# A change to a kernel

A Trainium2 kernel in Tile for eight cores. Each change is traced through the code before it is run; then its result is given, and at the end why.

## The reference

~~~python
import numpy as np
import jax
import jax.numpy as jnp
def _softmax(x, axis=-1):
    return jax.nn.softmax(x, axis=axis)
def _gelu(x):
    return jax.nn.gelu(x, approximate=True)
def _silu(x):
    return jax.nn.silu(x)
def _sigmoid(x):
    return jax.nn.sigmoid(x)
def _layernorm(x, axis=-1, eps=1e-05):
    m = jnp.mean(x, axis=axis, keepdims=True)
    v = jnp.var(x, axis=axis, keepdims=True)
    return (x - m) / jnp.sqrt(v + eps)
def _scatter_add(tgt, idx, src, axis=0):
    return tgt.at[idx].add(src)
def _segment_sum(src, seg, n):
    return jax.ops.segment_sum(src, seg, n)
kernel_name = 'mk_adaln_d1_jaxref_r8_c58ec4'
def setup_float32(seed: int=0):
    np.random.seed(seed)
    _w = jnp.asarray
    def _L0_attn_setup():
        import jax, jax.numpy as jnp
        import numpy as np
        N_HEADS = 16
        HIDDEN = 128
        HEAD_DIM = 64
        BSZ = 4
        SEQ = 128
        SCALE = HEAD_DIM ** (-0.5)
        key = jax.random.key(0)
        k_x, k_q, k_k, k_v, k_o = jax.random.split(key, 5)
        s = HIDDEN ** (-0.5)
        return {'x': jax.random.normal(k_x, (BSZ, SEQ, HIDDEN), dtype=jnp.float32), 'wq': jax.random.normal(k_q, (N_HEADS * HEAD_DIM, HIDDEN), dtype=jnp.float32) * s, 'wk': jax.random.normal(k_k, (N_HEADS * HEAD_DIM, HIDDEN), dtype=jnp.float32) * s, 'wv': jax.random.normal(k_v, (N_HEADS * HEAD_DIM, HIDDEN), dtype=jnp.float32) * s, 'wo': jax.random.normal(k_o, (HIDDEN, N_HEADS * HEAD_DIM), dtype=jnp.float32) * s}
    _L0_attn_in = _L0_attn_setup()
    def _L0_ffn_setup():
        import jax, jax.numpy as jnp
        import numpy as np
        B, T, C = (2, 128, 128)
        H = 512
        E_R, E_S, K = (8, 2, 2)
        def _rmsnorm(x, g):
            eps = jnp.finfo(x.dtype).eps
            return x * jax.lax.rsqrt(jnp.mean(x * x, axis=-1, keepdims=True) + eps) * g
        def _experts_mlp(x, g, W1, b1, W2, b2):
            xn = _rmsnorm(x, g)
            h = jnp.einsum('btc,ech->bteh', xn, W1) + b1
            h = jax.nn.gelu(h, approximate=False)
            return jnp.einsum('bteh,ehc->btec', h, W2) + b2
        key = jax.random.key(0)
        ks = jax.random.split(key, 12)
        s = 0.02
        return {'u': jax.random.normal(ks[0], (B, T, C), dtype=jnp.float32), 'g_shared': jnp.ones((C,), jnp.float32), 'W1_s': jax.random.normal(ks[1], (E_S, C, H), jnp.float32) * s, 'b1_s': jax.random.normal(ks[2], (E_S, H), jnp.float32) * s, 'W2_s': jax.random.normal(ks[3], (E_S, H, C), jnp.float32) * s, 'b2_s': jax.random.normal(ks[4], (E_S, C), jnp.float32) * s, 'g_routed': jnp.ones((C,), jnp.float32), 'W1_r': jax.random.normal(ks[5], (E_R, C, H), jnp.float32) * s, 'b1_r': jax.random.normal(ks[6], (E_R, H), jnp.float32) * s, 'W2_r': jax.random.normal(ks[7], (E_R, H, C), jnp.float32) * s, 'b2_r': jax.random.normal(ks[8], (E_R, C), jnp.float32) * s, 'centroids': jax.random.normal(ks[9], (C, E_R), jnp.float32) * s}
    _L0_ffn_in = _L0_ffn_setup()
    _L0_c = _w((lambda *s: np.random.randn(*s).astype(np.float32) * 0.05)(8, 128))
    _L0_wmod = _w((lambda *s: np.random.randn(*s).astype(np.float32) * 0.05)(128, 6 * 128) * 128 ** (-0.5))
    _d = {'L0_attn_x': _L0_attn_in['x'], 'L0_attn_wq': _L0_attn_in['wq'], 'L0_attn_wk': _L0_attn_in['wk'], 'L0_attn_wv': _L0_attn_in['wv'], 'L0_attn_wo': _L0_attn_in['wo'], 'L0_ffn_g_shared': _L0_ffn_in['g_shared'], 'L0_ffn_W1_s': _L0_ffn_in['W1_s'], 'L0_ffn_b1_s': _L0_ffn_in['b1_s'], 'L0_ffn_W2_s': _L0_ffn_in['W2_s'], 'L0_ffn_b2_s': _L0_ffn_in['b2_s'], 'L0_ffn_g_routed': _L0_ffn_in['g_routed'], 'L0_ffn_W1_r': _L0_ffn_in['W1_r'], 'L0_ffn_b1_r': _L0_ffn_in['b1_r'], 'L0_ffn_W2_r': _L0_ffn_in['W2_r'], 'L0_ffn_b2_r': _L0_ffn_in['b2_r'], 'L0_ffn_centroids': _L0_ffn_in['centroids'], 'L0_c': _L0_c, 'L0_wmod': _L0_wmod}
    _x0 = _d['L0_attn_x']
    _d['L0_attn_x'] = jax.random.normal(jax.random.fold_in(jax.random.key(0), 1), (8, 512, 128), dtype=_x0.dtype)
    del _x0
    return _d
def reference_float32(L0_attn_x, L0_attn_wq, L0_attn_wk, L0_attn_wv, L0_attn_wo, L0_ffn_g_shared, L0_ffn_W1_s, L0_ffn_b1_s, L0_ffn_W2_s, L0_ffn_b2_s, L0_ffn_g_routed, L0_ffn_W1_r, L0_ffn_b1_r, L0_ffn_W2_r, L0_ffn_b2_r, L0_ffn_centroids, L0_c, L0_wmod):
    def _L0_attn_ref(x, wq, wk, wv, wo):
        import jax, jax.numpy as jnp
        import numpy as np
        N_HEADS = 16
        HIDDEN = 128
        HEAD_DIM = 64
        BSZ = 4
        SEQ = 128
        SCALE = HEAD_DIM ** (-0.5)
        bsz, seqlen, _ = x.shape
        xq = jnp.einsum('bsh,oh->bso', x, wq)
        xk = jnp.einsum('bsh,oh->bso', x, wk)
        xv = jnp.einsum('bsh,oh->bso', x, wv)
        xq = xq.reshape(bsz, N_HEADS, seqlen, HEAD_DIM)
        xk = xk.reshape(bsz, N_HEADS, seqlen, HEAD_DIM)
        xv = xv.reshape(bsz, N_HEADS, seqlen, HEAD_DIM)
        scores = jnp.einsum('bhid,bhjd->bhij', xq, xk) * SCALE
        scores = jax.nn.softmax(scores, axis=-1)
        out = jnp.einsum('bhij,bhjd->bhid', scores, xv)
        out = out.reshape(bsz, seqlen, N_HEADS * HEAD_DIM)
        return jnp.einsum('bso,ho->bsh', out, wo)
    def _L0_ffn_ref(u, g_shared, W1_s, b1_s, W2_s, b2_s, g_routed, W1_r, b1_r, W2_r, b2_r, centroids):
        import jax, jax.numpy as jnp
        import numpy as np
        B, T, C = (2, 128, 128)
        H = 512
        E_R, E_S, K = (8, 2, 2)
        def _rmsnorm(x, g):
            eps = jnp.finfo(x.dtype).eps
            return x * jax.lax.rsqrt(jnp.mean(x * x, axis=-1, keepdims=True) + eps) * g
        def _experts_mlp(x, g, W1, b1, W2, b2):
            xn = _rmsnorm(x, g)
            h = jnp.einsum('btc,ech->bteh', xn, W1) + b1
            h = jax.nn.gelu(h, approximate=False)
            return jnp.einsum('bteh,ehc->btec', h, W2) + b2
        h_s = _experts_mlp(u, g_shared, W1_s, b1_s, W2_s, b2_s).sum(axis=-2)
        scores = jax.nn.sigmoid(u @ centroids)
        gpk, i_topk = jax.lax.top_k(scores, K)
        gk = gpk / scores.sum(axis=-1, keepdims=True)
        routed_all = _experts_mlp(u, g_routed, W1_r, b1_r, W2_r, b2_r)
        routed_topk = jnp.take_along_axis(routed_all, i_topk[..., None], axis=2)
        h_r = (gk[..., None] * routed_topk).sum(axis=-2)
        return u + h_s + h_r
    x = L0_attn_x
    mod = (_silu(L0_c) @ L0_wmod).reshape(L0_c.shape[0], 6, 1, -1)
    sa, ca, ga, sb, cb, gb = (mod[:, 0], mod[:, 1], mod[:, 2], mod[:, 3], mod[:, 4], mod[:, 5])
    ga = (2 * (ga >= 0) - 1) * jnp.maximum(jnp.abs(ga), 0.25)
    gb = (2 * (gb >= 0) - 1) * jnp.maximum(jnp.abs(gb), 0.25)
    h = _layernorm(x, axis=-1) * (1 + ca) + sa
    x = x + ga * _L0_attn_ref(h, L0_attn_wq, L0_attn_wk, L0_attn_wv, L0_attn_wo)
    h = _layernorm(x, axis=-1) * (1 + cb) + sb
    x = x + gb * _L0_ffn_ref(h, L0_ffn_g_shared, L0_ffn_W1_s, L0_ffn_b1_s, L0_ffn_W2_s, L0_ffn_b2_s, L0_ffn_g_routed, L0_ffn_W1_r, L0_ffn_b1_r, L0_ffn_W2_r, L0_ffn_b2_r, L0_ffn_centroids)
    return x
_drawn_inputs = setup_float32
def setup_float32(seed=0):
    import zlib
    import numpy as np
    out = dict(_drawn_inputs(seed))
    spreads = {'L0_ffn_g_shared': (1.0, 0.6), 'L0_ffn_g_routed': (1.0, 0.6)}
    factors = {'L0_ffn_W1_s': 2.922,
     'L0_ffn_b1_s': 8.0,
     'L0_ffn_W2_s': 2.837,
     'L0_ffn_b2_s': 8.0,
     'L0_ffn_W1_r': 8.0,
     'L0_ffn_b1_r': 8.0,
     'L0_ffn_W2_r': 8.0,
     'L0_ffn_b2_r': 44.843,
     'L0_ffn_centroids': 8.0}
    for name, (base, spread) in spreads.items():
        noise = np.random.default_rng([zlib.crc32(name.encode()), seed]).standard_normal(out[name].shape)
        drawn = base * np.exp(spread * noise) if base else spread * noise
        out[name] = jnp.asarray(drawn.astype(out[name].dtype))
    for name, factor in factors.items():
        out[name] = (out[name] * factor).astype(out[name].dtype)
    return out
def setup_inputs():
    return {k: jnp.asarray(v).astype(jnp.bfloat16) for k, v in setup_float32(0).items()}
def reference(**inputs):
    out = reference_float32(**{k: v.astype(jnp.float32) for k, v in inputs.items()})
    return jax.tree.map(lambda v: v.astype(jnp.bfloat16), out)
~~~

## The kernel

This version passes the check below.

~~~python
from contextlib import ExitStack
from concourse import mybir, bass
import concourse.tile as tile
from concourse.masks import make_identity
AF = mybir.ActivationFunctionType
ALU = mybir.AluOpType
BF = mybir.dt.bfloat16
F32 = mybir.dt.float32
ET = mybir.EngineType
SHIFT = -40.0
PSUM = bass.MemoryType.PSUM
def input_shard_spec():
    b = ("core_a", "core_b", "hbm")
    return {"L0_attn_x": (b, None, None), "L0_c": (b, None)}
def bc(ap, shape):
    return ap.broadcast_to(shape)
def kernel(tc, ins, outs):
    nc = tc.nc
    out = outs[0]
    V, A, G, T = nc.vector, nc.scalar, nc.gpsimd, nc.tensor
    with ExitStack() as es:
        cp = es.enter_context(tc.tile_pool(name="const", bufs=1))
        wp = es.enter_context(tc.tile_pool(name="work", bufs=2))
        es.enter_context(tc.manual_schedule(engines={ET.PE, ET.Activation, ET.DVE, ET.Pool}))
        xin = ins["L0_attn_x"]
        X0 = cp.tile([128, 128], BF, name="X0")
        X1 = cp.tile([128, 3, 128], BF, name="X1")
        col = cp.tile([128, 3], BF, name="col")
        W3 = [cp.tile([128, 8, 128], BF, name=f"W{i}") for i in range(3)]
        wmA = cp.tile([128, 256], BF, name="wmA")
        wmB = cp.tile([128, 512], BF, name="wmB")
        wo = cp.tile([128, 1024], BF, name="wo")
        b1t = cp.tile([10, 512], BF, name="b1t")
        b2 = cp.tile([10, 128], BF, name="b2")
        cen = cp.tile([128, 8], BF, name="cen")
        W1 = cp.tile([128, 10, 512], BF, name="W1")
        W2 = cp.tile([128, 10, 4, 128], BF, name="W2")
        def xg(g):
            return X0[:] if g == 0 else X1[:, g - 1, :]
        def qkv(i, k):
            return dict(out=W3[i][:], in_=ins[k].rearrange("(b p) c -> p b c" if i == 2 else "(p b) c -> p b c", b=8))
        nc.sync.dma_start(out=X0[:], in_=xin[0].rearrange("(h q p) c -> q h p c", h=2, q=4)[0])
        nc.scalar.dma_start(out=col[:, 0:1], in_=ins["L0_c"].rearrange("a c -> c a"))
        G.dma_start(out=wmA[:], in_=ins["L0_wmod"][:, 0:256])
        nc.sync.dma_start(**qkv(0, "L0_attn_wq"))
        nc.sync.dma_start(**qkv(1, "L0_attn_wk"))
        nc.sync.dma_start(**qkv(2, "L0_attn_wv"))
        for hf in range(2):
            nc.sync.dma_start(out=X1[64 * hf:64 * hf + 64], in_=xin[0, 256 * hf + 64:256 * hf + 256, :].rearrange("(g p) c -> p g c", p=64))
        nc.sync.dma_start(out=wmB[:], in_=ins["L0_wmod"][:, 256:768])
        nc.sync.dma_start(out=wo[:], in_=ins["L0_attn_wo"][:, :])
        nc.sync.dma_start(out=col[:, 1:2], in_=ins["L0_ffn_g_shared"][:].rearrange("(c a) -> c a", a=1))
        nc.sync.dma_start(out=col[:, 2:3], in_=ins["L0_ffn_g_routed"][:].rearrange("(c a) -> c a", a=1))
        nc.sync.dma_start(out=cen[:], in_=ins["L0_ffn_centroids"][:, :])
        nc.sync.dma_start(out=b1t[0:2, :], in_=ins["L0_ffn_b1_s"][:, :])
        nc.sync.dma_start(out=b1t[2:10, :], in_=ins["L0_ffn_b1_r"][:, :])
        nc.sync.dma_start(out=W1[:, 0:2], in_=ins["L0_ffn_W1_s"].rearrange("e c h -> c e h"))
        nc.sync.dma_start(out=W1[:, 2:10], in_=ins["L0_ffn_W1_r"].rearrange("e c h -> c e h"))
        nc.sync.dma_start(out=W2[:, 0:2], in_=ins["L0_ffn_W2_s"].rearrange("e (p k) c -> p e k c", k=4))
        nc.sync.dma_start(out=W2[:, 2:10], in_=ins["L0_ffn_W2_r"].rearrange("e (p k) c -> p e k c", k=4))
        nc.sync.dma_start(out=b2[0:8, :], in_=ins["L0_ffn_b2_r"][:, :])
        nc.sync.dma_start(out=b2[8:10, :], in_=ins["L0_ffn_b2_s"][:, :])
        A.preload_act_table_set("natural_log_exp_and_others")
        warm = cp.tile([128, 512], BF, name="warm")
        V.memset(warm[:], 0.0)
        idf = cp.tile([128, 128], F32, name="idf")
        make_identity(nc, idf[:])
        idb = cp.tile([128, 128], BF, name="idb")
        G.tensor_copy(idb[:], idf[:])
        mhalf = cp.tile([128, 3, 1], F32, name="mhalf")
        G.memset(mhalf[:], -0.5)
        ebase = cp.tile([128, 8], F32, name="ebase")
        G.memset(ebase[:], 2.718281828459045)
        hT, QT, KT, VA, OT = [], [], [], [], []
        for g in range(4):
            hT.append(cp.tile([128, 128], BF, name=f"hT{g}"))
            QT.append(cp.tile([128, 2, 16, 32], BF, name=f"QT{g}"))
            KT.append(cp.tile([128, 2, 16, 32], BF, name=f"KT{g}"))
            VA.append(cp.tile([128, 2, 2, 4, 65], BF, name=f"VA{g}"))
            OT.append(cp.tile([128, 8, 128], BF, name=f"OT{g}"))
            G.memset(VA[g][:, :, :, :, 64:65], 1.0)
        WT = [cp.tile([128, 1024], BF, name=f"WT{i}") for i in range(3)]
        WoT = cp.tile([128, 8, 128], BF, name="WoT")
        mrow = cp.tile([128, 4, 128], F32, name="mrow")
        gbb = cp.tile([128, 128], BF, name="gbb")
        saca = cp.tile([128, 2], F32, name="saca")
        b1T = cp.tile([128, 4, 10], F32, name="b1T")
        cenf = cp.tile([128, 8], F32, name="cenf")
        Rall = cp.tile([128, 8, 2, 4, 1], F32, name="Rall")
        xT = cp.tile([128, 512], BF, name="xT")
        lg = cp.tile([128, 4, 8], F32, name="lg")
        pw = cp.tile([128, 4, 8], F32, name="pw")
        bounce = nc.dram_tensor("bounce", [512, 128], F32)
        base4 = cp.tile([128, 4, 128], F32, name="base4")
        psI = tc.tile_pool(name="psI", bufs=1, space=PSUM)
        pi_ = psI.__enter__()
        bk = [pi_.tile([128, 512], F32, name=f"bk{i}") for i in range(8)]
        def mt(shape, dt, name):
            return pm_.tile(shape, dt, tag="m", name=name)
        def small(name, n=1):
            return wp.tile([128, n], F32, tag=name, name=name)
        def rstd_pool(var, eps, tag):
            e, r = small(tag + "e"), small(tag + "r")
            G.tensor_scalar(e[:], var, eps, None, op0=ALU.add)
            G.tensor_tensor(r[:], e[:], mhalf[:, 0], op=ALU.pow)
            return r
        def rstd_act(var, eps, tag):
            e, r = small(tag + "e"), small(tag + "r")
            A.activation(e[:], var, AF.Ln, bias=eps)
            A.activation(r[:], e[:], AF.Exp, scale=-0.5)
            return r
        def stats(x, mv):
            st = small("bs6", 6)
            V.bn_stats(st[:], x)
            V.bn_aggr(mv, st[:])
        def ln1_t(g, xn):
            pt = mt([128, 128], BF, "pt")
            T.transpose(pt[:], xn[:], idb[:])
            return pt
        def ln1_b(g, pt):
            V.tensor_scalar(hT[g][:], pt[:], saca[:, 1:2], saca[:, 0:1], op0=ALU.mult, op1=ALU.add)
        def wtr(i, pa, pb):
            for b in range(8):
                T.transpose((pa if b < 5 else pb)[:, 128 * (b % 5):128 * (b % 5) + 128], W3[i][:, b, :], idb[:])
        def wev(i, pa, pb):
            for cp_, p, lo, n in ((V.tensor_copy, pa, 0, 5), (A.copy, pb, 5, 3)):
                cp_(WT[i][:].rearrange("h (c b q) -> h b c q", b=8, c=16)[:, lo:lo + n], p[:, 0:128 * n].rearrange("h (b c q) -> h b c q", b=n, c=16))
        def qkm(g, i, half, pq):
            for c in range(8):
                pos = 4 * (c % 2) + c // 2
                for hf in range(2):
                    T.matmul(pq[64 * hf:64 * hf + 64, 64 * pos:64 * pos + 64], lhsT=WT[i][:, 64 * (8 * half + c):64 * (8 * half + c) + 64],
                             rhs=hT[g][:, 64 * hf:64 * hf + 64], start=True, stop=True)
        def qkc(g, i, half, pq, copy, pp=slice(0, 2), lo=0, hi=8):
            copy((QT, KT)[i][g][:, pp, 8 * half + lo:8 * half + hi, :], pq[:].rearrange("p (c q t) -> p q c t", c=8, q=2)[:, pp, lo:hi, :])
        def qk(g, i, half, copy):
            pq = mt([128, 512], F32, "pq")
            qkm(g, i, half, pq)
            qkc(g, i, half, pq, copy)
        def vproj(g, hf, copy):
            wv = WT[2][:].rearrange("p (i j r) -> p i j r", i=2, j=4)
            pv = mt([128, 512], F32, "pv")
            for pp in range(2):
                for j in range(4):
                    T.matmul(pv[32 * j:32 * j + 32, 256 * pp:256 * pp + 256], lhsT=hT[g][:, 64 * hf + 32 * pp:64 * hf + 32 * pp + 32],
                             rhs=wv[:, :, j, :], start=True, stop=True, tile_position=(0, 32 * j))
            copy(VA[g][:, hf, :, :, 0:64], pv[:].rearrange("p (a b d) -> p a b d", a=2, b=4))
        St, Pt, Ot = {}, {}, {}
        def S_(n):
            q, jb = n // 4, n % 4
            g, pp = q // 2, q % 2
            S = St[n] = ps_.tile([128, 2, 512], F32, tag="s", name="S")
            for hd in range(2):
                T.matmul(S[:, hd, :], lhsT=KT[g][64 * hd:64 * hd + 64, pp, 4 * jb:4 * jb + 4, :],
                         rhs=QT[g][64 * hd:64 * hd + 64, pp, :, :], start=True, stop=True)
        def E_(n):
            P = Pt[n] = wp.tile([128, 2, 512], BF, tag="P", name="P", bufs=6)
            A.activation(P[:], St.pop(n)[:], AF.Exp, scale=0.125, bias=SHIFT)
        def AV_(n):
            q, jb = n // 4, n % 4
            g, pp = q // 2, q % 2
            if jb == 0:
                Ot[q] = po_.tile([128, 2, 512], F32, tag="o", name="O")
            P = Pt.pop(n)
            O = Ot[q][:, :, 0:260].rearrange("p h (b d) -> p h b d", b=4)
            for hd in range(2):
                for ib in range(4):
                    T.matmul(O[:, hd, ib, :], lhsT=P[:, hd, 128 * ib:128 * ib + 128], rhs=VA[g][:, hd, pp, jb, :],
                             start=(jb == 0 and ib == 0), stop=(jb == 3 and ib == 3), skip_group_check=True)
            if jb == 3:
                norm(q)
        Ons = {}
        def norm(q):
            O = Ot.pop(q)[:, :, 0:260].rearrange("p h (b d) -> p h b d", b=4)
            V.reciprocal(Rall[:, q], O[:, :, :, 64:65])
            On = Ons[q] = wp.tile([128, 2, 4, 64], BF, tag="On", name="On", bufs=4)
            V.tensor_mul(On[:], O[:, :, :, 0:64], bc(Rall[:, q], [128, 2, 4, 64]))
        def otr(q):
            g, pp = q // 2, q % 2
            pT = mt([128, 2, 2, 128], BF, "pT")
            for hd in range(2):
                for i2 in range(2):
                    T.transpose(pT[:, hd, i2, :], Ons[q][:, hd, 2 * i2:2 * i2 + 2, :], idb[:])
            dst = OT[g][:].rearrange("p k (h q t) -> p h k q t", h=2, q=2)[:, :, :, pp, :]
            V.tensor_copy(dst, pT[:].rearrange("p h i (c t) -> p h (i c) t", c=4))
        st = [dict() for _ in range(4)]
        def post1(g):
            py = st[g]["py"] = mt([128, 128], F32, "py")
            T.matmul(py[:], lhsT=idb[:], rhs=xg(g), start=True, stop=False)
            for k in range(8):
                T.matmul(py[:], lhsT=OT[g][:, k, :], rhs=WoT[:, k, :], start=False, stop=(k == 7))
        def post2(g):
            py = st[g]["py"]
            mv = small("mv", 2)
            stats(py[:], mv[:])
            x1 = st[g]["x1"] = wp.tile([128, 128], F32, tag="x1", name="x1")
            V.tensor_copy(x1[:], py[:])
            r = rstd_pool(mv[:, 1:2], 1e-5, "b")
            u = st[g]["u"] = wp.tile([128, 128], F32, tag="u", name="u")
            G.tensor_scalar(u[:], x1[:], mv[:, 0:1], r[:], op0=ALU.subtract, op1=ALU.mult)
            G.tensor_mul(u[:], u[:], mrow[:, 2, :])
            G.tensor_add(u[:], u[:], mrow[:, 1, :])
        def msq(u):
            junk = wp.tile([128, 128], F32, tag="junk", name="junk")
            ms = small("ms")
            V.tensor_tensor_reduce(junk[:], u[:], u[:], 1.0 / 128, 0.0, op0=ALU.mult, op1=ALU.add, accum_out=ms[:])
            return ms
        def post3(g):
            u = st[g]["u"]
            r2 = rstd_pool(msq(u)[:], 1.1920929e-07, "c")
            ur = st[g]["ur"] = wp.tile([128, 128], BF, tag="ur", name="ur")
            G.tensor_scalar(ur[:], u[:], r2[:], None, op0=ALU.mult)
        def post4(g):
            pt = mt([128, 128], BF, "ptu")
            T.transpose(pt[:], st[g]["ur"][:], idb[:])
            V.tensor_copy(xT[:].rearrange("c (h q t) -> c h q t", h=2, q=4)[:, :, g, :], pt[:].rearrange("c (h t) -> c h t", h=2))
        def post5(g):
            u, x1 = st[g]["u"], st[g]["x1"]
            pu = mt([128, 128], F32, "pu")
            T.transpose(pu[:], u[:], idf[:])
            uT = st[g]["uT"] = wp.tile([128, 128], F32, tag="uT", name="uT")
            V.tensor_copy(uT[:], pu[:])
            bs = wp.tile([128, 128], F32, tag="bs", name="bs")
            G.tensor_mul(bs[:], u[:], mrow[:, 3, :])
            G.tensor_add(bs[:], bs[:], x1[:])
            for hf in range(2):
                nc.sync.dma_start(out=bounce[256 * hf + 64 * g:256 * hf + 64 * g + 64, :], in_=bs[64 * hf:64 * hf + 64, :])
        def post6(g):
            pl = mt([128, 8], F32, "pl")
            T.matmul(pl[:], lhsT=st[g]["uT"][:], rhs=cenf[:], start=True, stop=True)
            V.tensor_copy(lg[:, g, :], pl[:])
            nl = small("nl", 8)
            V.tensor_scalar(nl[:], lg[:, g, :], -1.0, 87.0, op0=ALU.mult, op1=ALU.min)
            if g < 3:
                A.activation(pw[:, g, :], nl[:], AF.Exp)
            else:
                G.tensor_tensor(pw[:, g, :], ebase[:], nl[:], op=ALU.pow)
        def chain1(g):
            py = st[g]["py"]
            mv = small("mv", 2)
            stats(py[:], mv[:])
            r = rstd_pool(mv[:, 1:2], 1e-5, "b")
            tt = wp.tile([128, 128], F32, tag="tt", name="tt")
            V.scalar_tensor_tensor(tt[:], in0=py[:], scalar=mv[:, 0:1], in1=mrow[:, 2, :], op0=ALU.subtract, op1=ALU.mult)
            x1 = st[g]["x1"] = wp.tile([128, 128], F32, tag="x1", name="x1")
            V.tensor_copy(x1[:], py[:])
            st[g]["tt"], st[g]["r"] = tt, r
        def chain2(g):
            u = st[g]["u"] = wp.tile([128, 128], F32, tag="u", name="u")
            V.scalar_tensor_tensor(u[:], in0=st[g]["tt"][:], scalar=st[g]["r"][:], in1=mrow[:, 1, :], op0=ALU.mult, op1=ALU.add)
            st[g]["r2"] = rstd_pool(msq(u)[:], 1.1920929e-07, "c")
        def chain3(g):
            ur = st[g]["ur"] = wp.tile([128, 128], BF, tag="ur", name="ur")
            V.tensor_scalar(ur[:], st[g]["u"][:], st[g]["r2"][:], None, op0=ALU.mult)
        def warmup(k, n=512):
            for _ in range(k):
                T.matmul(bk[7][:, 0:n], lhsT=warm[:, 0:128], rhs=warm[:, 0:n], start=True, stop=True)
        warmup(7)
        mv0 = cp.tile([128, 2], F32, name="mv0")
        stats(X0[:], mv0[:])
        r0 = rstd_act(mv0[:, 1:2], 1e-5, "a")
        cf = small("cf")
        sl = small("sl")
        shl = cp.tile([128, 2], BF, name="shl")
        V.tensor_scalar(cf[:], col[:, 0:1], -87.0, None, op0=ALU.max)
        A.activation(sl[:], cf[:], AF.Exp, scale=-1.0)
        xn0 = wp.tile([128, 128], BF, tag="xn0", name="xn0")
        V.tensor_scalar(xn0[:], X0[:], mv0[:, 0:1], r0[:], op0=ALU.subtract, op1=ALU.mult)
        V.tensor_scalar(sl[:], sl[:], 1.0, None, op0=ALU.add)
        V.reciprocal(sl[:], sl[:])
        V.tensor_scalar(cf[:], col[:, 0:1], 1.0, None, op0=ALU.mult)
        V.tensor_scalar(shl[:, 0:1], sl[:], cf[:], None, op0=ALU.mult)
        V.scalar_tensor_tensor(shl[:, 1:2], in0=sl[:], scalar=cf[:], in1=shl[:, 0:1], op0=ALU.mult, op1=ALU.subtract)
        pt0 = bk[0][:].bitcast(BF)
        T.transpose(pt0[:, 0:128], xn0[:], idb[:])
        pm = bk[1]
        pwb = [bk[i][:].bitcast(BF) for i in range(2, 6)]
        wtr(0, pwb[0], pwb[1])
        warmup(2)
        for k in range(2):
            for q in range(2):
                T.matmul(pm[:, k:k + 1], lhsT=wmA[:, 128 * k:128 * k + 128], rhs=shl[:, q:q + 1], start=(q == 0), stop=(q == 1))
        wev(0, pwb[0], pwb[1])
        V.tensor_copy(saca[:, 0:1], pm[:, 0:1])
        V.tensor_scalar(saca[:, 1:2], pm[:, 1:2], 1.0, None, op0=ALU.add)
        V.tensor_scalar(hT[0][:], pt0[:, 0:128], saca[:, 1:2], saca[:, 0:1], op0=ALU.mult, op1=ALU.add)
        wtr(1, pwb[2], pwb[3])
        qkm(0, 0, 0, bk[6])
        qkm(0, 0, 1, bk[7])
        wev(1, pwb[2], pwb[3])
        qkc(0, 0, 0, bk[6], V.tensor_copy, slice(0, 1))
        qkc(0, 0, 1, bk[7], A.copy, slice(0, 1))
        qkm(0, 1, 0, bk[0])
        qkm(0, 1, 1, bk[1])
        qkc(0, 1, 0, bk[0], V.tensor_copy, slice(0, 1))
        qkc(0, 0, 1, bk[7], A.copy, slice(1, 2))
        qkc(0, 0, 0, bk[6], A.copy, slice(1, 2))
        qkc(0, 1, 1, bk[1], V.tensor_copy, slice(0, 1))
        qkc(0, 1, 0, bk[0], V.tensor_copy, slice(1, 2))
        qkc(0, 1, 1, bk[1], V.tensor_copy, slice(1, 2))
        psI.__exit__(None, None, None)
        pm_ = es.enter_context(tc.tile_pool(name="psM", bufs=2, space=PSUM, reuse_waits="tile"))
        psO = tc.tile_pool(name="psO", bufs=1, space=PSUM, reuse_waits="tile", side="right")
        po_ = psO.__enter__()
        psS = tc.tile_pool(name="psS", bufs=2, space=PSUM, reuse_waits="tile")
        ps_ = psS.__enter__()
        def wvt():
            p2 = mt([128, 1024], BF, "pw2")
            for b in range(8):
                T.transpose(p2[:, 128 * b:128 * b + 128], W3[2][:, b, :], idb[:])
            V.tensor_copy(WT[2][:], p2[:])
        S_(0)
        E_(0)
        S_(1)
        bg = {n: [] for n in range(33)}
        mvs = cp.tile([128, 3, 2], F32, name="mvs")
        r13 = cp.tile([128, 3, 1], F32, name="r13")
        xns = [cp.tile([128, 128], BF, name=f"xn{g}") for g in range(1, 4)]
        def ln1_rest():
            for g in range(3):
                stats(X1[:, g, :], mvs[:, g, :])
            G.tensor_scalar(r13[:], mvs[:, :, 1:2], 1e-5, None, op0=ALU.add)
            G.tensor_tensor(r13[:], r13[:], mhalf[:], op=ALU.pow)
            for g in range(3):
                G.tensor_scalar(xns[g][:], X1[:, g, :], mvs[:, g, 0:1], r13[:, g], op0=ALU.subtract, op1=ALU.mult)
        def late_const():
            prow = mt([128, 512], F32, "prow")
            for q in range(2):
                T.matmul(prow[:], lhsT=bc(shl[:, q:q + 1], [128, 128]), rhs=wmB[:], start=(q == 0), stop=(q == 1))
            V.tensor_copy(mrow[:], prow[:].rearrange("p (k c) -> p k c", k=4))
            for k in (0, 3):
                m = mrow[:, k, :]
                ge = wp.tile([128, 128], F32, tag="ge", name="ge")
                lt = wp.tile([128, 128], F32, tag="lt", name="lt")
                hi = wp.tile([128, 128], F32, tag="hi", name="hi")
                lo = wp.tile([128, 128], F32, tag="lo", name="lo")
                G.tensor_scalar(ge[:], m, 0.0, None, op0=ALU.is_ge)
                G.tensor_scalar(lt[:], m, 0.0, None, op0=ALU.is_lt)
                G.tensor_scalar(hi[:], m, 0.25, None, op0=ALU.max)
                G.tensor_scalar(lo[:], m, -0.25, None, op0=ALU.min)
                G.tensor_mul(ge[:], ge[:], hi[:])
                G.tensor_mul(lt[:], lt[:], lo[:])
                G.tensor_add(m, ge[:], lt[:])
            G.tensor_scalar(mrow[:, 2, :], mrow[:, 2, :], 1.0, None, op0=ALU.add)
            G.tensor_copy(gbb[:], mrow[:, 3, :])
        def late_b1():
            p = mt([128, 4, 10], BF, "pb1")
            for k in range(4):
                T.transpose(p[:, k, :], b1t[:].rearrange("e (p k) -> e k p", k=4)[:, k, :], idb[0:10, 0:10])
            V.tensor_copy(b1T[:], p[:])
            G.tensor_copy(cenf[:], cen[:])
        def w1s(e0, e1):
            V.tensor_scalar(W1[:, e0:e1], W1[:, e0:e1], col[:, 1 + (e0 >= 2):2 + (e0 >= 2)], None, op0=ALU.mult)
        def w2s(e):
            V.tensor_mul(W2[:, e], W2[:, e], bc(gbb[:].rearrange("p (a c) -> p a c", a=1), [128, 4, 128]))
        def b2s():
            G.tensor_mul(b2[:], b2[:], gbb[0:10, :])
        def add(n, f, *a):
            bg[n].append(lambda: f(*a))
        def hTn(g):
            ln1_b(g, ln1_t(g, xns[g - 1]))
        def ga_wo(h):
            def f():
                p = mt([128, 512], BF, "pwo")
                for k in range(4):
                    T.transpose(p[:, 128 * k:128 * k + 128], wo[:, 512 * h + 128 * k:512 * h + 128 * k + 128], idb[:])
                V.tensor_mul(WoT[:, 4 * h:4 * h + 4], p[:].rearrange("p (k c) -> p k c", k=4), bc(mrow[:, 0:1, :], [128, 4, 128]))
            return f
        C = V.tensor_copy
        add(0, ln1_rest)
        add(0, wvt)
        add(1, vproj, 0, 0, C)
        add(2, vproj, 0, 1, C)
        add(2, late_const)
        add(3, hTn, 1)
        add(4, qk, 1, 0, 0, C)
        add(5, qk, 1, 0, 1, C)
        add(5, qk, 1, 1, 0, C)
        add(7, otr, 0)
        add(7, qk, 1, 1, 1, C)
        add(8, vproj, 1, 0, A.copy)
        add(8, vproj, 1, 1, C)
        for g in (1, 2):
            b = 8 * g
            add(b, hTn, g + 1)
            add(b + 2 + (g == 1), qk, g + 1, 0, 0, C)
            add(b + 3 + (g == 1), qk, g + 1, 0, 1, C)
            add(b + 4 + (g == 1), qk, g + 1, 1, 0, C)
            add(b + 6, qk, g + 1, 1, 1, C)
            add(b + 7, vproj, g + 1, 0, A.copy)
            add(b + 8, vproj, g + 1, 1, C)
        for q in range(1, 7):
            bg[4 * q + 6 - (q > 4)].insert(0, lambda q=q: otr(q))
        add(9, ga_wo(0))
        add(11, ga_wo(1))
        for g in range(2):
            p = 8 * g + 11 + 2 * (g == 0)
            add(p, post1, g)
            bg[p + 1].insert(0, lambda g=g: post2(g))
            add(p + 4, post3, g)
            add(p + 6, post4, g)
            add(p + 5, post5, g)
            add(p + 6, post6, g)
        add(26, post1, 2)
        bg[27].insert(0, lambda: chain1(2))
        add(28, chain2, 2)
        add(29, chain3, 2)
        add(30, post4, 2)
        add(30, post5, 2)
        add(31, post6, 2)
        add(15, late_b1)
        add(24, w1s, 0, 2)
        add(25, w1s, 2, 5)
        add(26, w1s, 5, 8)
        add(27, w1s, 8, 10)
        add(27, b2s)
        avs = {4: [0, 1], 5: [2], 6: [3], 7: [4], 8: [5, 6], 22: [20, 21]}
        for n in range(9, 32):
            avs.setdefault(n, [n - 2 if n < 22 else n - 1])
        for n in range(33):
            if n == 32:
                AV_(31)
                for f in bg[n]:
                    f()
                break
            if n + 1 < 32 and n > 0:
                S_(n + 1)
            if n > 0:
                E_(n)
            for k in avs.get(n, []):
                AV_(k)
            for f in bg[n]:
                f()
            if n > 23:
                dm = mt([128, 256], F32, "dm")
                T.matmul(dm[:], lhsT=idb[:], rhs=warm[:, 0:256], start=True, stop=True)
        psS.__exit__(None, None, None)
        psH = es.enter_context(tc.tile_pool(name="psH", bufs=4, space=PSUM, reuse_waits="tile"))
        acc = cp.tile([128, 4, 128], F32, name="acc")
        G4 = cp.tile([128, 4, 10], F32, name="G4")
        gT = cp.tile([10, 512], F32, name="gT")
        gTb = cp.tile([10, 512], BF, name="gTb")
        GTs, Ys = {}, {}
        ORD = [0, 2, 3, 4, 5, 6, 7, 8, 9, 1]
        def up(i, lo=0, hi=256, rep=1):
            e, hb = ORD[i // 4], i % 4
            if i not in GTs:
                GTs[i] = wp.tile([128, 512], BF, tag="gl", name="gl", bufs=18)
            n = hi - lo
            H = psH.tile([128, 2, n], F32, tag="h", name="H")
            for _ in range(rep):
                T.matmul(H[:], lhsT=W1[:, e, :].rearrange("c (p k) -> c k p", k=4)[:, hb, :],
                         rhs=xT[:].rearrange("c (h t) -> c h t", h=2)[:, :, lo:hi], start=True, stop=True)
            A.activation(GTs[i][:].rearrange("p (h t) -> p h t", h=2)[:, :, lo:hi], H[:], AF.Gelu, bias=b1T[:, hb, e:e + 1])
        def down(i):
            k, hb = i // 4, i % 4
            e = ORD[k]
            if hb == 0:
                Ys[k] = psY.tile([128, 4, 128], F32, tag="y", name="Y")
            for t in range(4):
                T.matmul(Ys[k][:, t, :], lhsT=GTs[i][:].rearrange("h (p t) -> h t p", t=4)[:, t, :], rhs=W2[:, e, hb, :],
                         start=(hb == 0 and t == 0), stop=(hb == 3 and t == 3), skip_group_check=True)
        def router():
            sc = wp.tile([128, 4, 8], F32, tag="sc", name="sc")
            m8 = wp.tile([128, 4, 8], F32, tag="m8", name="m8")
            mk = wp.tile([128, 4, 8], F32, tag="mk", name="mk")
            sm = wp.tile([128, 4, 1], F32, tag="sm", name="sm")
            gt = wp.tile([128, 4, 10], F32, tag="gt", name="gt")
            V.memset(gt[:, :, 8:10], 1.0)
            for g in range(4):
                V.max(m8[:, g, :], lg[:, g, :])
            V.tensor_tensor(mk[:], lg[:], bc(m8[:, :, 1:2], [128, 4, 8]), op=ALU.is_ge)
            V.tensor_scalar(sc[:], pw[:], 1.0, None, op0=ALU.add)
            V.reciprocal(sc[:], sc[:])
            V.reduce_sum(sm[:], sc[:], axis=mybir.AxisListType.X)
            V.tensor_mul(mk[:], mk[:], sc[:])
            V.reciprocal(sm[:], sm[:])
            V.tensor_mul(gt[:, :, 0:8], mk[:], bc(sm[:], [128, 4, 8]))
            return gt
        def router1(gt):
            pg = mt([10, 4, 128], F32, "pg")
            for g in range(4):
                T.transpose(pg[:, g, :], gt[:, g, :], idf[:])
            V.tensor_copy(gT[:].rearrange("e (h q t) -> e q h t", h=2, q=4), pg[:].rearrange("e q (h t) -> e q h t", h=2))
            G.tensor_copy(gTb[:], gT[:])
        def router2():
            p4 = mt([128, 4, 10], F32, "p4")
            for t in range(4):
                T.transpose(p4[:, t, :], gT[:].rearrange("e (p t) -> e t p", t=4)[:, t, :], idf[0:10, 0:10])
            V.tensor_copy(G4[:], p4[:])
        def bias2():
            pb = mt([128, 4, 128], F32, "pb")
            for t in range(4):
                T.matmul(pb[:, t, :], lhsT=gTb[:].rearrange("e (p t) -> e t p", t=4)[:, t, :], rhs=b2[:], start=True, stop=True)
            V.tensor_add(acc[:], acc[:], pb[:])
        def combine(k):
            e = ORD[k]
            for t in range(4):
                V.scalar_tensor_tensor(acc[:, t, :], in0=Ys[k][:, t, :], scalar=G4[:, t, e - 2:e - 1], in1=acc[:, t, :], op0=ALU.mult, op1=ALU.add)
        NE = 10
        for i in range(4):
            up(i, 0, 192)
        otr(7)
        post1(3)
        chain1(3)
        for i in range(4, NE):
            up(i, 0, 192, 2 if i < NE - 2 else 4)
        chain2(3)
        post5(3)
        chain3(3)
        post6(3)
        post4(3)
        psO.__exit__(None, None, None)
        psY = es.enter_context(tc.tile_pool(name="psY", bufs=2, space=PSUM, side="right", reuse_waits="tile"))
        for i in range(NE):
            up(i, 192, 256, 2)
            if i == 4:
                nc.sync.dma_start(out=base4[:], in_=bounce[:, :].rearrange("(p t) c -> p t c", t=4))
                w2s(0)
            if i == 7:
                w2s(2)
        L = 6
        for i in range(NE, 40 + L):
            if i < 40:
                up(i)
            if i == NE:
                for j in range(NE - L):
                    down(j)
                V.tensor_copy(acc[:], Ys[0][:])
                gt = router()
            down(i - L)
            k = (i - L) // 4
            if i - L == 4:
                w2s(3)
            if i - L == 5:
                w2s(4)
            if i == 12:
                router1(gt)
            if i == 15:
                router2()
                combine(1)
            if i == 17:
                bias2()
            if (i - L) % 4 == 3:
                if 1 < k < 9:
                    combine(k)
                if 1 <= k < 7:
                    w2s(ORD[k + 3])
                if k == 5:
                    V.tensor_add(acc[:], acc[:], base4[:])
        OB = [cp.tile([128, 2, 128], BF, name=f"OB{h}") for h in range(2)]
        for h in range(2):
            V.tensor_add(OB[h][:], Ys[9][:, 2 * h:2 * h + 2, :], acc[:, 2 * h:2 * h + 2, :])
        every = [cp.tile([128, 8, 256], BF, name=f"every{h}") for h in range(2)]
        with tc.collective(replica_groups=[list(range(8))], shared_outs=[e[:] for e in every], sems=2) as cc:
            for h in range(2):
                cc.remote_dma_broadcast_einops(every[h][:], OB[h][:].rearrange("p g c -> p (g c)"), remote_sem=cc.sems[h], repeat="R p f -> S p R f")
            for h in range(2):
                cc.wait_inc(cc.sems[h], 16, acquire=[every[h][:]])
        for h in range(2):
            nc.sync.dma_start(out=out.rearrange("b (p t) c -> p b t c", t=4)[:, :, 2 * h:2 * h + 2, :], in_=every[h][:].rearrange("p b (t c) -> p b t c", t=2))
~~~

## The check

Each version is built for the chip and then run in the instruction-level simulator with its race detector on. The run must end, and the outputs must be finite and agree with the reference within bounds. A version can fail by a data race, a semaphore race, a deadlock, NaN or inf, wrong values, a read of memory that it has not written, or a refusal by the build. The simulator fills memory that was never written with NaN and refuses most reads of bytes that still belong to an earlier tile. Tile gives a tile its slot at its first write; tiles of one tag take their slots in the order in which the code first writes them, while other ready work may be reordered; a deadlock over slots is found when the kernel is built.

## Change 1, to the kernel above

~~~diff
--- before.py
+++ after.py
@@ -90,6 +90,7 @@
         xT = cp.tile([128, 512], BF, name="xT")
         lg = cp.tile([128, 4, 8], F32, name="lg")
         pw = cp.tile([128, 4, 8], F32, name="pw")
+        nl = cp.tile([128, 4, 8], F32, name="nl")
         bounce = nc.dram_tensor("bounce", [512, 128], F32)
         base4 = cp.tile([128, 4, 128], F32, name="base4")
         psI = tc.tile_pool(name="psI", bufs=1, space=PSUM)
@@ -145,6 +146,20 @@
                     T.matmul(pv[32 * j:32 * j + 32, 256 * pp:256 * pp + 256], lhsT=hT[g][:, 64 * hf + 32 * pp:64 * hf + 32 * pp + 32],
                              rhs=wv[:, :, j, :], start=True, stop=True, tile_position=(0, 32 * j))
             copy(VA[g][:, hf, :, :, 0:64], pv[:].rearrange("p (a b d) -> p a b d", a=2, b=4))
+        VS = {}
+        def vfull(g, hf, copy):
+            if hf == 0:
+                VS[g] = wp.tile([128, 16, 65], BF, tag="VS", name="VS")
+                G.memset(VS[g][:, :, 64:65], 1.0)
+            pv = mt([128, 512], F32, "pv")
+            T.matmul(pv[:], lhsT=hT[g][:], rhs=WT[2][:, 512 * hf:512 * hf + 512], start=True, stop=True)
+            copy(VS[g][:, 8 * hf:8 * hf + 8, 0:64], pv[:].rearrange("p (c d) -> p c d", c=8))
+            if hf == 1:
+                vb = nc.dram_tensor(f"vb{g}", [128, 1040], BF)
+                nc.sync.dma_start(out=vb[:, :], in_=VS[g][:].rearrange("p c d -> p (c d)"))
+                for h in range(4):
+                    nc.sync.dma_start(out=VA[g][:, h // 2, h % 2, :, :].rearrange("p k d -> p (k d)"),
+                                      in_=vb[32 * h:32 * h + 32, :].rearrange("t (j x) -> j t x", j=4))
         St, Pt, Ot = {}, {}, {}
         def S_(n):
             q, jb = n // 4, n % 4
@@ -229,12 +244,11 @@
             pl = mt([128, 8], F32, "pl")
             T.matmul(pl[:], lhsT=st[g]["uT"][:], rhs=cenf[:], start=True, stop=True)
             V.tensor_copy(lg[:, g, :], pl[:])
-            nl = small("nl", 8)
-            V.tensor_scalar(nl[:], lg[:, g, :], -1.0, 87.0, op0=ALU.mult, op1=ALU.min)
-            if g < 3:
-                A.activation(pw[:, g, :], nl[:], AF.Exp)
-            else:
-                G.tensor_tensor(pw[:, g, :], ebase[:], nl[:], op=ALU.pow)
+            V.tensor_scalar(nl[:, g, :], lg[:, g, :], -1.0, 87.0, op0=ALU.mult, op1=ALU.min)
+            if g == 2:
+                A.activation(pw[:, 0:3, :], nl[:, 0:3, :], AF.Exp)
+            elif g == 3:
+                G.tensor_tensor(pw[:, g, :], ebase[:], nl[:, g, :], op=ALU.pow)
         def chain1(g):
             py = st[g]["py"]
             mv = small("mv", 2)
@@ -372,51 +386,47 @@
         add(1, vproj, 0, 0, C)
         add(2, vproj, 0, 1, C)
         add(2, late_const)
-        add(3, hTn, 1)
-        add(4, qk, 1, 0, 0, C)
-        add(5, qk, 1, 0, 1, C)
-        add(5, qk, 1, 1, 0, C)
-        add(7, otr, 0)
-        add(7, qk, 1, 1, 1, C)
-        add(8, vproj, 1, 0, A.copy)
+        add(4, hTn, 1)
+        add(5, qk, 1, 0, 0, C)
+        add(5, qk, 1, 0, 1, A.copy)
+        add(6, otr, 0)
+        add(6, qk, 1, 1, 0, C)
+        add(6, qk, 1, 1, 1, A.copy)
+        add(7, vproj, 1, 0, A.copy)
+        add(7, hTn, 2)
         add(8, vproj, 1, 1, C)
+        add(9, otr, 1)
+        add(9, ga_wo(0))
+        add(10, ga_wo(1))
+        add(12, hTn, 3)
         for g in (1, 2):
             b = 8 * g
-            add(b, hTn, g + 1)
-            add(b + 2 + (g == 1), qk, g + 1, 0, 0, C)
-            add(b + 3 + (g == 1), qk, g + 1, 0, 1, C)
-            add(b + 4 + (g == 1), qk, g + 1, 1, 0, C)
-            add(b + 6, qk, g + 1, 1, 1, C)
-            add(b + 7, vproj, g + 1, 0, A.copy)
-            add(b + 8, vproj, g + 1, 1, C)
-        for q in range(1, 7):
-            bg[4 * q + 6 - (q > 4)].insert(0, lambda q=q: otr(q))
-        add(9, ga_wo(0))
-        add(11, ga_wo(1))
-        for g in range(2):
-            p = 8 * g + 11 + 2 * (g == 0)
+            add(b + (1 if g == 1 else 0), vfull, g + 1, 0, A.copy)
+            add(b + 1, vfull, g + 1, 1, C)
+            add(b + 3, qk, g + 1, 0, 0, C)
+            add(b + 3, qk, g + 1, 0, 1, C)
+            add(b + 4, qk, g + 1, 1, 0, C)
+            add(b + 4, qk, g + 1, 1, 1, A.copy)
+        for q in range(2, 7):
+            bg[4 * q + 5].insert(0, lambda q=q: otr(q))
+        for g in range(3):
+            p = (13, 21, 26)[g]
             add(p, post1, g)
-            bg[p + 1].insert(0, lambda g=g: post2(g))
-            add(p + 4, post3, g)
-            add(p + 6, post4, g)
-            add(p + 5, post5, g)
-            add(p + 6, post6, g)
-        add(26, post1, 2)
-        bg[27].insert(0, lambda: chain1(2))
-        add(28, chain2, 2)
-        add(29, chain3, 2)
-        add(30, post4, 2)
-        add(30, post5, 2)
-        add(31, post6, 2)
-        add(15, late_b1)
+            bg[p + 1].insert(0, lambda g=g: chain1(g))
+            add(p + 2 + (g < 2), chain2, g)
+            add(p + 3 + 2 * (g < 2), chain3, g)
+            add(p + 4 + 3 * (g < 2), post4, g)
+            add(p + 4 + 3 * (g < 2), post5, g)
+            add(p + 5 + 3 * (g < 2), post6, g)
+        add(18, late_b1)
         add(24, w1s, 0, 2)
         add(25, w1s, 2, 5)
         add(26, w1s, 5, 8)
         add(27, w1s, 8, 10)
         add(27, b2s)
-        avs = {4: [0, 1], 5: [2], 6: [3], 7: [4], 8: [5, 6], 22: [20, 21]}
-        for n in range(9, 32):
-            avs.setdefault(n, [n - 2 if n < 22 else n - 1])
+        avs = {4: [0, 1], 5: [2, 3], 6: [4], 7: [5, 6]}
+        for n in range(8, 32):
+            avs[n] = [n - 1]
         for n in range(33):
             if n == 32:
                 AV_(31)
@@ -431,7 +441,7 @@
                 AV_(k)
             for f in bg[n]:
                 f()
-            if n > 23:
+            if n > 25:
                 dm = mt([128, 256], F32, "dm")
                 T.matmul(dm[:], lhsT=idb[:], rhs=warm[:, 0:256], start=True, stop=True)
         psS.__exit__(None, None, None)
~~~

### Trace

1. The hunks, in order.
 - New const tile `nl` [128, 4, 8] F32, 128 bytes per partition.
 - New `vfull`: tag `VS` in `wp` (2 slots of 2080 bytes), a `pv` tile of tag `m`, DRAM tensors `vb{g}`, and DMAs into `VA[g]`.
 - `post6`: `nl[:, g, :]`; one Exp over `pw[:, 0:3, :]` at g == 2; pow at g == 3.
 - Schedule: `hTn`, `qk`, `otr`, `ga_wo`, `late_b1` move. `vfull` replaces `vproj` for groups 2 and 3. Groups 0 and 1 go through `chain1..3` instead of `post2/post3`. `avs` has lag 1 from n = 8.
 - `dm` starts at n = 26 instead of 24.

2. `nl` and `pw`. The chain slots are p = 13, 21, 26, so `post6` runs at 13+8 = 21, 21+8 = 29 and 26+5 = 31. Each writes `nl[:, g, :]`, and the Exp at 31 follows all three writes in trace order. `pw[:, 3]` is written at `post6(3)`; `router` reads all of `pw` later. The old small tag `nl` has no remaining user. Each name is written before its read.

3. Group 0/1 chains. `chain1` at 14, 22, 27; `chain2` at 16, 24, 28; `chain3` at 18, 26, 29; `post4`/`post5` at 20, 28, 30. Is a two-slot tag pinned? `x1`: g0 from 14 to 20, g1 from 22 to 28, g2 from 27 to 30, so at most two are live. `u`: 16–20, 24–28, 28–30. At n = 28 the appended order puts g = 1's `post4` and `post5` before g = 2's `chain2`; even otherwise two slots suffice. `tt` and `br` live two or three slots, with at most two live. `py` is written at 13 and read at 14 by a callback inserted first. At 26 `py` and `dm` fill the two `m` slots, then 27 begins with `chain1(2)`. No cycle appears.

4. `chain1` operands. `V.scalar_tensor_tensor(tt[:], in0=py[:], ... in1=mrow[:, 2, :])` has one PSUM input and one SBUF input; the scalar `mv` is a pointer. The Trainium skill's PSUM page permits one PSUM tensor input for VectorE, so this is legal. `mrow[:, 2]` gets its +1 on Pool in `late_const` at n = 2, before 14.

5. Attention order. `avs`: 4→[0,1], 5→[2,3], 6→[4], 7→[5,6], 8→[7], 9→[8], …, 31→[30], and 31 at the end. Every index occurs once, ascending. `P` has six slots: by n = 4, `E_(0..4)` have written five before `AV_(0)`. `otr(0)` at 6 follows `norm(0)` at 5; `otr(1)` at 9 follows `AV_(7)` at 8; `otr(2)` at 13 follows `AV_(11)` at 12; `otr(6)` at 29 follows `AV_(27)` at 28. `post1(0)` at 13 has OT[0] from 6 and 9, and WoT from 9 and 10. `post1(2)` at 26 has `otr(4)` at 21 and `otr(5)` at 25.

6. Projections before use. `S_(8)` is issued at n = 7; group 1's `qk` are all at 5 and 6. `S_(16)` at n = 15; group 2's `qk` are at 11 and 12, with `hTn(2)` at 7. `S_(24)` at n = 23; group 3's `qk` are at 19 and 20, with `hTn(3)` at 12. `vproj(1)` at 7 and 8 precedes `AV_(8)` at 9. `vfull(2)` runs at 9 and 9 (8+1 and 8+1, hf 0 appended first); `vfull(3)` at 16 and 17. `AV_(16)` comes at 17, `AV_(24)` at 25. Trace order is right everywhere.

7. `vfull` legality. The matmul writes [128, 512] F32, exactly one 2 KiB bank, with `start=True`. The copies read PSUM on ScalarE and VectorE, both allowed, and write bf16 to SBUF. Pool's memset touches only SBUF. The store moves 1040 elements per partition: 16·65. The loads have a destination [128, 260] and a source [4, 32, 260], both 33280 elements. Does the differing rank stop the build? The X0 load already pairs [128, 128] with a [2, 64, 128] source and is accepted, so the same pairing of shapes is accepted here.

8. DRAM ordering: `vb` is written by one DMA and read by four. The Trainium skill's DMA page says one queue does not order these, so a semaphore is needed. Tile tracks read-after-write by access history and generates all semaphores; `vb` is a named tensor accessed through its own APs, like `bounce`. The loads overwrite Pool's ones in `VA[g][..., 64:65]` with the ones copied from `VS`, so the denominators stay defined.

9. Key order in `VA`. What must row 32j+t of block k hold? Old `vproj`: `wv` has column 512i + 128j + r, `wv[:, :, j, :]` goes to partitions 32j.., and the free index gives k = 2i + r//64. So the chunk is c = 8i + 2j + r//64 = 8(k//2) + 2j + k%2. For WT[2], `wvt` places block b at 128b from a `"(b p) c -> p b c"` load, so its columns are in natural order and column//64 is c.

10. The K side: `pos = 4 * (c % 2) + c // 2` within each half, and `qkc` stores at `8 * half + pos`. Position 4·jb + j therefore holds c = 8(jb//2) + 2j + jb%2, equal to the old V order. jb = 0: c = 0, 2, 4, 6. jb = 3: c = 9, 11, 13, 15. The diff leaves `qkm` and `qkc` untouched, and groups 2 and 3 use them through `qk`.

11. The new V side: `VS[g][:, 8 * hf:8 * hf + 8, 0:64]` stores chunk c at c in natural order. The load is `vb[32h:32h+32, :].rearrange("t (j x) -> j t x", j=4)` with x = 260 = 4·65, so row 32j+t takes chunks 4j..4j+3 and block k holds c = 4j + k. jb = 0: c = 0, 4, 8, 12. jb = 3: c = 3, 7, 11, 15. The K side has 0, 2, 4, 6 and 9, 11, 13, 15. Agreement needs 8(k//2) + 2j + k%2 = 4j + k: for j = 0, k = 2 this is 8 against 2. Only some pairs match, such as j = 0, k = 0 and j = 3, k = 3.

12. Does a later step undo this? `AV_` takes `lhsT=P[:, hd, ...]`, whose partitions are K positions of block jb, and `rhs=VA[g][:, hd, pp, jb, :]`. The contraction pairs row by row, so key c's weight multiplies another chunk's value. Summing over jb does not repair it, because the pairing is wrong inside each product. The token index t and the head (h//2, h%2) do match. The ones column is unaffected, so results stay finite.

13. Size. Scores have spread near 1, so the weights are far from uniform, and the value part beyond the plain mean is replaced by an unrelated one. Attention output error is of the order of the output itself in groups 2 and 3, half of the tokens. It enters the residual with |ga| at least 0.25: roughly 0.05 against x of spread 1. It also moves the router's logits, which can change the top-2 choice. The bounds are not printed, which leaves some doubt.

14. Space: two VS slots add 4160 bytes plus 128 for `nl`; the large tiles total well below the limit. No other fault was found.

15. Ranking: the only certain fault is the V chunk order from `"t (j x) -> j t x"` against the unchanged `pos` of K. It holds on every schedule, leaves everything finite and written, and raises no race. The forecast is a completed run whose groups 2 and 3 carry wrong attention values.

Verdict before the run: it gives wrong values (chance of passing: 6 in 100).

### Result

The version gave wrong values.

~~~text
AssertionError: relative error 7.485050e-02 > 2e-2
assert 0.07485049970467911 < 0.02
~~~

## Trying a fix

Steps 9 to 11 found it: K's `pos` puts chunk 8(k//2) + 2j + k%2 at block k, row group j, while `vfull` supplies 4j + k. The 7.485050e-02 against 2e-2 fits step 12's wrong pairing. Permuting the `VS` store mends both groups and leaves the DMAs contiguous.

~~~diff
--- before.py
+++ after.py
@@ -154,5 +154,5 @@
             pv = mt([128, 512], F32, "pv")
             T.matmul(pv[:], lhsT=hT[g][:], rhs=WT[2][:, 512 * hf:512 * hf + 512], start=True, stop=True)
-            copy(VS[g][:, 8 * hf:8 * hf + 8, 0:64], pv[:].rearrange("p (c d) -> p c d", c=8))
+            copy(VS[g][:].rearrange("p (j i b) d -> p i j b d", j=4, i=2)[:, hf, :, :, 0:64], pv[:].rearrange("p (j b d) -> p j b d", j=4, b=2))
             if hf == 1:
                 vb = nc.dram_tensor(f"vb{g}", [128, 1040], BF)
~~~

Chunk 8hf + 2j + b now goes to slot 4j + 2hf + b. The load turns that slot into row group j, block 2hf + b, exactly K's order. Both sides of the copy are [128, 4, 2, 64], and the two halves fill all 16 slots once. Space, DMAs and instruction count stay the same. The remaining risk is a smaller value error hidden under 7.485050e-02; the chains and the merged Exp show none in the code. Chance of passing: 93 in 100.

The patched version passed the check.

The run confirms that storing V's chunks in K's order cures the fault: the error is within 2e-2, as the forecast expected. It does not cover a chip, where the patched version was not run. No wait is added, and `vfull`, the DRAM round trip and the new schedule all stay, so nothing of the change is given up. The source pattern of the reload was another place to mend (not run).

## Why change 1 failed

The rule that decides the case: both operands of a contraction must list the keys in one order, here the same chunk at each row group and key block. It comes from the code. Before the change `vproj` kept it through `rhs=wv[:, :, j, :]`, which picks V's columns in K's order. The pairing is the program's own, so a chip would pair the same wrong chunks (not run).

The trace in hindsight. The forecast of wrong values was right. Steps 9 to 11 decided it: the old V order, K's order and the new V order written as formulas, then compared.

Step 12 is too wide as worded: "key c's weight multiplies another chunk's value" holds for 12 of the 16 (j, k) blocks. The pairs (0,0), (0,1), (3,2) and (3,3) match. The conclusion stands.

Step 13's sizes, "Scores have spread near 1" and "roughly 0.05", were estimates given without a derivation; the run shows only the total error, not its parts. Step 14 called space "well below the limit" without a sum; the run reached the comparison, so the build accepted it.

Step 8's DRAM ordering lines stand unchanged in the patched version. That shows the simulator raised no objection and settles nothing about a chip.

To carry over. When a change routes one operand of a contraction through a new layout, write the chunk index at each (row group, block) as a formula for both operands and compare all pairs, since the first and last pairs can match while most others do not.
